# Moving the router-logits product and its PSUM evacuation to a different bank and an earlier place in the main loop

A Trainium2 kernel in raw Bass, reviewed for correctness before it was run.

## The reference

~~~python
import numpy as np
import jax
import jax.numpy as jnp
def _softmax(x, axis=-1):
    return jax.nn.softmax(x, axis=axis)
def _gelu(x):
    return jax.nn.gelu(x, approximate=True)
def _silu(x):
    return jax.nn.silu(x)
def _sigmoid(x):
    return jax.nn.sigmoid(x)
def _layernorm(x, axis=-1, eps=1e-05):
    m = jnp.mean(x, axis=axis, keepdims=True)
    v = jnp.var(x, axis=axis, keepdims=True)
    return (x - m) / jnp.sqrt(v + eps)
def _scatter_add(tgt, idx, src, axis=0):
    return tgt.at[idx].add(src)
def _segment_sum(src, seg, n):
    return jax.ops.segment_sum(src, seg, n)
kernel_name = 'mk_conv_attn_hybrid_d2_conv_nhwc256_r4_900e4d'
def setup_inputs(seed: int=0):
    np.random.seed(seed)
    _w = jnp.asarray
    def _rec_inputs():
        import jax
        import jax.numpy as jnp
        _gk = jax.random.key(seed)
        x = -8.268e-05 + 0.9999 * jax.random.normal(jax.random.fold_in(_gk, 1), (16, 56, 56, 64), jnp.float32)
        return x
    x = _rec_inputs()
    def _L0_conv_setup():
        import jax, jax.numpy as jnp
        import numpy as np
        EPS = 1e-05
        M_PER_GROUP = 16
        ITER_NUM = 5
        def _iter_norm_whiten(x, gamma, beta):
            B, H, W, C = x.shape
            g = C // M_PER_GROUP
            m = M_PER_GROUP
            N = B * H * W
            xt = jnp.transpose(x, (3, 0, 1, 2)).reshape(C, N)
            mu = jnp.mean(xt, axis=1, keepdims=True)
            f = xt - mu
            fg = f.reshape(g, m, N)
            cov = jnp.einsum('gmn,gkn->gmk', fg, fg) / (jnp.float32(N) - 1.0)
            eye = jnp.eye(m, dtype=x.dtype)
            cov = (1.0 - EPS) * cov + EPS * eye
            trace = jnp.trace(cov, axis1=1, axis2=2)[:, None, None]
            sigma = cov / trace
            P = jnp.broadcast_to(eye, (g, m, m))
            for _ in range(ITER_NUM):
                P = (3.0 * P - P @ P @ P @ sigma) / 2.0
            wm = P / jnp.sqrt(trace)
            f_hat = jnp.einsum('gmk,gkn->gmn', wm, fg).reshape(C, B, H, W)
            out = jnp.transpose(f_hat, (1, 2, 3, 0))
            return gamma * out + beta
        key = jax.random.key(seed)
        k1, = jax.random.split(key, 1)
        x = jax.random.normal(k1, (16, 56, 56, 64), dtype=jnp.float32)
        gamma = jnp.ones((1, 1, 1, 64), dtype=jnp.float32)
        beta = jnp.zeros((1, 1, 1, 64), dtype=jnp.float32)
        return {'x': x, 'gamma': gamma, 'beta': beta}
    _L0_conv_all = _L0_conv_setup()
    _L0_conv_in = {k: v for k, v in _L0_conv_all.items() if k in ('gamma', 'beta')}
    del _L0_conv_all
    def _L1_attn_setup():
        import jax, jax.numpy as jnp
        import numpy as np
        WINDOW = 16
        EPS = 1e-05
        key = jax.random.key(seed)
        k1, = jax.random.split(key, 1)
        x = jax.random.normal(k1, (2, 4096, 64), dtype=jnp.float32)
        gamma = jnp.ones((64,), dtype=jnp.float32)
        beta = jnp.zeros((64,), dtype=jnp.float32)
        return {'x': x, 'gamma': gamma, 'beta': beta}
    _L1_attn_all = _L1_attn_setup()
    _L1_attn_in = {k: v for k, v in _L1_attn_all.items() if k in ('gamma', 'beta')}
    del _L1_attn_all
    def _L1_ffn_setup():
        import jax, jax.numpy as jnp
        import numpy as np
        NUM_EXPERTS = 8
        TOP_K = 2
        B, S, D = (8, 2048, 64)
        def _moe(tokens, router_w, w1, b1, w2, b2):
            N = tokens.shape[0]
            E = router_w.shape[0]
            logits = tokens.astype(jnp.float32) @ router_w.astype(jnp.float32).T
            probs = jax.nn.softmax(logits, axis=-1)
            rw, re = jax.lax.top_k(probs, TOP_K)
            if TOP_K > 1:
                rw = rw / jnp.maximum(rw.sum(-1, keepdims=True), 1e-12)
            rw = rw.astype(tokens.dtype)
            combine = jnp.zeros((N, E), tokens.dtype).at[jnp.arange(N)[:, None], re].set(rw)
            out = tokens
            for e in range(E):
                h = jax.nn.gelu(tokens @ w1[e] + b1[e], approximate=False)
                y = h @ w2[e] + b2[e]
                out = out + combine[:, e:e + 1] * y
            return out
        key = jax.random.key(seed)
        ks = jax.random.split(key, 4)
        scale = 1.0 / np.sqrt(D).astype(np.float32)
        return {'input_embeddings': jax.random.normal(ks[0], (B, S, D), jnp.float32), 'router_w': jax.random.normal(ks[1], (NUM_EXPERTS, D), jnp.float32) * scale, 'w1': jax.random.normal(ks[2], (NUM_EXPERTS, D, D), jnp.float32) * scale, 'b1': jnp.zeros((NUM_EXPERTS, D), jnp.float32), 'w2': jax.random.normal(ks[3], (NUM_EXPERTS, D, D), jnp.float32) * scale, 'b2': jnp.zeros((NUM_EXPERTS, D), jnp.float32)}
    _L1_ffn_all = _L1_ffn_setup()
    _L1_ffn_in = {k: v for k, v in _L1_ffn_all.items() if k in ('router_w', 'w1', 'b1', 'w2', 'b2')}
    del _L1_ffn_all
    return {'x': x, 'L0_conv_gamma': _L0_conv_in['gamma'], 'L0_conv_beta': _L0_conv_in['beta'], 'L1_attn_gamma': _L1_attn_in['gamma'], 'L1_attn_beta': _L1_attn_in['beta'], 'L1_ffn_router_w': _L1_ffn_in['router_w'], 'L1_ffn_w1': _L1_ffn_in['w1'], 'L1_ffn_b1': _L1_ffn_in['b1'], 'L1_ffn_w2': _L1_ffn_in['w2'], 'L1_ffn_b2': _L1_ffn_in['b2']}
def reference(x, L0_conv_gamma, L0_conv_beta, L1_attn_gamma, L1_attn_beta, L1_ffn_router_w, L1_ffn_w1, L1_ffn_b1, L1_ffn_w2, L1_ffn_b2):
    import jax
    import jax.numpy as jnp
    def _L0_conv_ref(x, gamma, beta):
        import jax, jax.numpy as jnp
        import numpy as np
        EPS = 1e-05
        M_PER_GROUP = 16
        ITER_NUM = 5
        def _iter_norm_whiten(x, gamma, beta):
            B, H, W, C = x.shape
            g = C // M_PER_GROUP
            m = M_PER_GROUP
            N = B * H * W
            xt = jnp.transpose(x, (3, 0, 1, 2)).reshape(C, N)
            mu = jnp.mean(xt, axis=1, keepdims=True)
            f = xt - mu
            fg = f.reshape(g, m, N)
            cov = jnp.einsum('gmn,gkn->gmk', fg, fg) / (jnp.float32(N) - 1.0)
            eye = jnp.eye(m, dtype=x.dtype)
            cov = (1.0 - EPS) * cov + EPS * eye
            trace = jnp.trace(cov, axis1=1, axis2=2)[:, None, None]
            sigma = cov / trace
            P = jnp.broadcast_to(eye, (g, m, m))
            for _ in range(ITER_NUM):
                P = (3.0 * P - P @ P @ P @ sigma) / 2.0
            wm = P / jnp.sqrt(trace)
            f_hat = jnp.einsum('gmk,gkn->gmn', wm, fg).reshape(C, B, H, W)
            out = jnp.transpose(f_hat, (1, 2, 3, 0))
            return gamma * out + beta
        return _iter_norm_whiten(x, gamma, beta)
    def _L1_attn_ref(x, gamma, beta):
        import jax, jax.numpy as jnp
        import numpy as np
        WINDOW = 16
        EPS = 1e-05
        B, N, D = x.shape
        w = WINDOW
        W = 2 * w + 1
        scale = D ** (-0.5)
        kv_pad = jnp.pad(x, ((0, 0), (w, w), (0, 0)))
        idx = jnp.arange(N)[:, None] + jnp.arange(W)[None, :]
        windows = kv_pad[:, idx]
        scores = jnp.einsum('bnd,bnwd->bnw', x, windows) * scale
        attn = jax.nn.softmax(scores, axis=-1)
        out = jnp.einsum('bnw,bnwd->bnd', attn, windows)
        mu = jnp.mean(out, axis=-1, keepdims=True)
        var = jnp.var(out, axis=-1, keepdims=True)
        out = (out - mu) * jax.lax.rsqrt(var + EPS) * gamma + beta
        return out
    def _L1_ffn_ref(input_embeddings, router_w, w1, b1, w2, b2):
        import jax, jax.numpy as jnp
        import numpy as np
        NUM_EXPERTS = 8
        TOP_K = 2
        B, S, D = (8, 2048, 64)
        def _moe(tokens, router_w, w1, b1, w2, b2):
            N = tokens.shape[0]
            E = router_w.shape[0]
            logits = tokens.astype(jnp.float32) @ router_w.astype(jnp.float32).T
            probs = jax.nn.softmax(logits, axis=-1)
            rw, re = jax.lax.top_k(probs, TOP_K)
            if TOP_K > 1:
                rw = rw / jnp.maximum(rw.sum(-1, keepdims=True), 1e-12)
            rw = rw.astype(tokens.dtype)
            combine = jnp.zeros((N, E), tokens.dtype).at[jnp.arange(N)[:, None], re].set(rw)
            out = tokens
            for e in range(E):
                h = jax.nn.gelu(tokens @ w1[e] + b1[e], approximate=False)
                y = h @ w2[e] + b2[e]
                out = out + combine[:, e:e + 1] * y
            return out
        b, s, d = input_embeddings.shape
        tokens = input_embeddings.reshape(b * s, d)
        return _moe(tokens, router_w, w1, b1, w2, b2).reshape(b, s, d)
    def _gn(v, G=32, eps=1e-05):
        B_, H_, W_, C_ = v.shape
        g = v.reshape(B_, H_, W_, G, C_ // G)
        m = jnp.mean(g, axis=(1, 2, 4), keepdims=True)
        s = jnp.var(g, axis=(1, 2, 4), keepdims=True)
        return ((g - m) / jnp.sqrt(s + eps)).reshape(v.shape)
    def _ln_c(v, eps=1e-06):
        m = jnp.mean(v, axis=-1, keepdims=True)
        s = jnp.var(v, axis=-1, keepdims=True)
        return (v - m) / jnp.sqrt(s + eps)
    def _ln_t(v, eps=1e-05):
        m = jnp.mean(v, axis=-1, keepdims=True)
        s = jnp.var(v, axis=-1, keepdims=True)
        return (v - m) / jnp.sqrt(s + eps)
    def _to_tokens(v):
        B_, H_, W_, C_ = v.shape
        return v.reshape(B_, H_ * W_, C_)
    def _from_tokens(t, like):
        return t.reshape(like.shape)
    x = _L0_conv_ref(x, L0_conv_gamma, L0_conv_beta)
    t = _to_tokens(x)
    t = t + _L1_attn_ref(_ln_t(t), L1_attn_gamma, L1_attn_beta)
    t = t + _L1_ffn_ref(_ln_t(t), L1_ffn_router_w, L1_ffn_w1, L1_ffn_b1, L1_ffn_w2, L1_ffn_b2)
    x = _from_tokens(t, x)
    return x
_drawn_inputs = setup_inputs
def setup_inputs(seed=0):
    import zlib
    import numpy as np
    out = dict(_drawn_inputs(seed))
    spreads = {'L0_conv_gamma': (1.0, 0.2),
     'L0_conv_beta': (0.0, 0.1),
     'L1_attn_gamma': (1.0, 0.2),
     'L1_attn_beta': (0.0, 0.1),
     'L1_ffn_b1': (0.0, 0.505),
     'L1_ffn_b2': (0.0, 0.322)}
    factors = {}
    for name, (base, spread) in spreads.items():
        noise = np.random.default_rng([zlib.crc32(name.encode()), seed]).standard_normal(out[name].shape)
        drawn = base * np.exp(spread * noise) if base else spread * noise
        out[name] = jnp.asarray(drawn.astype(out[name].dtype))
    for name, factor in factors.items():
        out[name] = (out[name] * factor).astype(out[name].dtype)
    return out
~~~

## The kernel before

This version passed the check below.

Parts that the change does not touch are left out, as marked.

~~~python
import concourse.bass as bass
from concourse import mybir
from contextlib import ExitStack
H = 2
BLK = 64
NB = 7
CH = NB * BLK
C = 64
WIN = 16
KEYS = BLK + 2 * WIN
E = 8
PARTS = 3
CP = 32
M_GROUP = 16
ITERS = 5
EPS_W = 1e-5
EPS_LN = 1e-5
SLOT2 = [0, 1, 0, 1, 0, 1, 2]
SLOT3 = [0, 1, 2, 0, 1, 2, 3]
ROUTE_GEXP = 3
def hybrid_kernel(nc, x, g0, b0, g1, b1v, rw, w1, b1, w2, b2, k_eye, k_fold, k_group, k_block, k_band,
                  k_rank, k_sel, out):
    f32, bf16, f32r = mybir.dt.float32, mybir.dt.bfloat16, mybir.dt.float32r
    ALU, ACT, AX = mybir.AluOpType, mybir.ActivationFunctionType, mybir.AxisListType
    IMGS, HH, WW, _ = x.shape
    NP = IMGS // H
    TOK = HH * WW
    CPI = TOK // CH
    G = NP * CPI
    N = IMGS * TOK
    PTOK = H * TOK // 128
    assert CPI == 7 and G % 2 == 0 and PTOK * 128 == H * TOK
    SCALE = float(C) ** -0.5
# ... lines 34 to 37 left out
    spill = nc.dram_tensor("tn_spill", (G, 128, CH), f32).ap()
    ctx = ExitStack()
    with ctx:
        def sb(name, shape, dt=f32):
            return ctx.enter_context(nc.sbuf_tensor(name, shape, dt))
        def pb(name, shape):
            return ctx.enter_context(nc.psum_tensor(name, shape, f32))
        def sem(name):
            return ctx.enter_context(nc.semaphore(name))
# ... lines 47 to 55 left out
        white = sb("white", [128, H, C])
        router = sb("router", [128, H, E])
        neg_mean = sb("neg_mean", [128, 1])
        w1_hi = sb("w1_hi", [128, E * C], f32r)
# ... lines 60 to 65 left out
        ARENA = 9840
        arena = sb("arena", [128, ARENA])
        logits = sb("logits", [128, NB * CPI, E])
        def carve(at, shape, dt=f32, rows=128):
            n = 1
            for s in shape:
                n *= s
            assert at[0] + (n if dt != bf16 else n // 2) <= ARENA, (at, n)
            view = arena[0:rows, at[0]:at[0] + (n if dt != bf16 else (n + 1) // 2)]
            at[0] += n if dt != bf16 else (n + 1) // 2
            if dt != f32:
                view = view.bitcast(dt)
# ... lines 78 to 120 left out
        with nc.sbuf_tensor("yb", [128, 7, CH], f32) as yb:
# ... lines 122 to 130 left out
        tn_s = sb("tn_s", [128, 3, NB, C])
        tnt_s = sb("tnt_s", [128, 3, CH])
        st = sb("st", [128, 2, NB, 6])
        sm = sb("sm", [128, 10, 3, NB])
        top = sb("top", [128, 5, NB * CPI])
        p01 = pb("p01", [128, 2, 512])
        p2 = pb("p2", [128, 512])
        p34 = pb("p34", [128, 2, 512])
        p56 = pb("p56", [128, 2, 512])
# ... lines 140 to 144 left out
        s_x2 = [sem(f"x2_in{i}") for i in range(7)]
        s_xt, s_xts, s_y, s_ys, s_yb = sem("xt"), sem("xt_copied"), sem("y"), sem("y_copied"), sem("yb")
        s_v, s_w, s_ln, s_r, s_n = sem("norm_steps"), sem("norm_var"), sem("norm_log"), sem("norm_rsqrt"), sem("norm_newton")
        s_xc, s_xn = sem("y_centred"), sem("xn")
# ... lines 149 to 152 left out
        s_tc, s_tn = sem("t_centred"), sem("tn")
        s_res, s_tnt, s_tnts, s_l, s_ls = sem("resid"), sem("tn_t"), sem("tn_t_copied"), sem("logits"), sem("logits_copied")
        s_sp = [sem(f"spilled{i}") for i in range(3)]
        s_top, s_gap, s_gexp, s_comb = sem("top_steps"), sem("top_gap"), sem("top_exp"), sem("combined")
        s_td = [sem(f"tdup_in{i}") for i in range(2)]
        s_hi, s_lo, s_cs, s_cpt = sem("tn_hi"), sem("tn_lo"), sem("comb_steps"), sem("comb_parts")
# ... lines 159 to 162 left out
        def wait(eng, s, n):
            if not isinstance(n, int) or n > 0:
                eng.wait_ge(s, n)
        def walk(eng, step, period, chunks, skew):
            assert chunks % period == 0 and skew <= period
            for c in range(period):
                step(c, c, lambda d, c=c: d <= c)
            with eng.Fori(1, chunks // period) as i:
                for c in range(period):
                    step(i * period + c, c, lambda d: True)
            for c in range(skew):
                step(chunks + c, c, lambda d, c=c: d > c)
        def prv(c, d, n=7):
            return (c - d) % n
        def norms(has):
            lo = 0 if has(0) else 1 if has(3) else 2
            hi = 3 if has(4) else 2 if has(3) else 1
            return lo, hi
        def route_image(g, c):
            im = g // 7 - (1 if c == 6 else 2)
            return im if 0 <= im < NP and c != 5 else None
        blk = ctx.enter_context(nc.Block())
        @blk.sync
        def _(sp):
# ... lines 187 to 226 left out
            for k in range(3):
                spilled = sum(1 for c in range(7) if SLOT2[c] == k) * NP
                sp.wait_ge(s_sp[k], 16 * spilled)
            sp.wait_ge(s_s, G)
# ... lines 231 to 238 left out
        def _(pool):
            v = nc.gpsimd
            for dst, src in ((w1_f[0:64, :].rearrange("d (e f) -> d e f", e=E), w1.rearrange("e d f -> d e f")),
# ... lines 242 to 244 left out
                pool.dma_start(dst, src, allow_slow_non_contiguous=True).then_inc(s_weights, 16)
            v.memset(router[:, :, :], 0.0)
            v.memset(b2_f[:, 0:H * C], 0.0)
            v.memset(bet0_rows[:, :], 0.0)
# ... lines 249 to 253 left out
            for h in range(H):
                pool.dma_start(router[64 * h:64 * h + 64, h, :], rw.rearrange("e c -> c e"),
                               allow_slow_non_contiguous=True).then_inc(s_weights, 16)
                for p in range(PARTS):
# ... lines 258 to 273 left out
                r = slice(32 * p, 32 * p + 1)
                v.tensor_copy(bet0_rows[r, :].rearrange("p (b c) -> p b c", b=2),
                              b2_p[r, p, H * C:].unsqueeze(1).to_broadcast([1, 2, C])).then_inc(s_prep_pool, 1)
                n += 1
                pool.wait_ge(s_prep_pool, n)
            pool.wait_ge(s_prep, 1)
            for h in range(H):
                v.memset(qry[h], 0.0)
            v.memset(keys_t[:, 0, 0:WIN], 0.0)
            v.memset(keys_t[:, 6, WIN + CH:], 0.0).then_inc(s_zero, 1)
            def step(g, c, has):
                if has(5):
                    q, sl = g - 5, SLOT2[prv(c, 5)]
                    wait(pool, s_tn, q + 1)
                    v.tensor_tensor(resid[:, bass.ds(q * CH, CH)], t_s[:, sl].rearrange("p b c -> p (b c)"),
                                    tn_s[:, sl].rearrange("p b c -> p (b c)"), ALU.add).then_inc(s_res, 1)
                if has(2):
                    q = g - 2
                    wait(pool, s_p, q + 1)
                    pv = prob[:, :, :].rearrange("p h (b q) -> p (h b) q", b=NB)
                    v.tensor_tensor(pv, pv, band[:, :].unsqueeze(1).to_broadcast([KEYS, H * NB, BLK]),
                                    ALU.mult).then_inc(s_pm, 1)
                if has(3):
                    q, cq = g - 3, prv(c, 3)
                    sl = SLOT2[cq]
                    wait(pool, s_t, q + 1)
                    v.tensor_tensor(t_s[:, sl], t_s[:, sl], gam1[:, :].unsqueeze(1).to_broadcast([128, NB, C]),
                                    ALU.mult).then_inc(s_tp, 1)
                    wait(pool, s_tp, q + 1)
                    wait(pool, s_yb, q + 1)
                    v.tensor_tensor(t_s[:, sl], t_s[:, sl], yb[:, cq].rearrange("p (b c) -> p b c", b=NB),
                                    ALU.add).then_inc(s_t2, 1)
                if has(0):
                    wait(pool, s_xc, g + 1)
                    ybc = yb[:, c].rearrange("p (b c) -> p b c", b=NB)
                    v.tensor_tensor(ybc, ybc, bet1[:, :].unsqueeze(1).to_broadcast([128, NB, C]), ALU.add).then_inc(s_yb, 1)
            walk(pool, step, 7, G, 5)
            pool.wait_ge(s_s, G)
            v.memset(ct_s, 0.0)
            v.memset(cparts, 0.0).then_inc(s_zero, 1)
        @blk.scalar
        def _(act):
            a = nc.scalar
            a.preload_act_table_set("natural_log_exp_and_others")
            act.wait_ge(s_weights, 16 * (4 + H * (1 + PARTS)))
            a.activation(w1_hi[:, :], w1_f, ACT.Copy).then_inc(s_ca, 1)
            act.wait_ge(s_cd, 10)
            a.activation(small1[0:64, 3:4], small1[0:64, 0:1], ACT.Ln).then_inc(s_ca, 1)
            act.wait_ge(s_ca, 2)
            a.activation(small1[0:64, 4:5], small1[0:64, 3:4], ACT.Exp, scale=-0.5).then_inc(s_ca, 1)
            act.wait_ge(s_prep, 1)
            def step(g, c, has):
                if has(0):
                    wait(act, s_xt, g + 1)
                    wait(act, s_y, g)
                    a.activation(xt_s[:, :], p01[:, 0, 0:CH], ACT.Identity, bias=neg_mean[:, :]).then_inc(s_xts, 1)
                    wait(act, s_y, g + 1)
                    wait(act, s_t2, g - 6)
                    a.activation(yb[:, c, :], p01[:, 1, 0:CH], ACT.Copy).then_inc(s_ys, 1)
                if has(1):
                    q, cq = g - 1, prv(c, 1)
                    wait(act, s_xnt, q + 1)
                    wait(act, s_s, q - 1)
                    if isinstance(q, int) and q == 0:
                        act.wait_ge(s_zero, 2)
                    for h in range(H):
                        r = slice(64 * h, 64 * h + 64)
                        a.activation(qry[h][r, SLOT2[cq], :], p2[r, 0:CH], ACT.Copy)
                    if cq < 6:
                        a.activation(keys_t[:, cq + 1, 0:WIN], p2[:, CH - WIN:CH], ACT.Copy)
                    if cq > 0:
                        a.activation(keys_t[:, cq - 1, WIN + CH:], p2[:, 0:WIN], ACT.Copy)
                    a.activation(keys_t[:, cq, WIN:WIN + CH], p2[:, 0:CH], ACT.Copy).then_inc(s_xnts, 1)
                if has(3):
                    q = g - 3
                    wait(act, s_o, q + 1)
                    wait(act, s_w, g)
                    a.activation(sq[:, :, :], p7[:, 0:NB * (C + 1)].rearrange("p (b c) -> p b c", b=NB),
                                 ACT.Square).then_inc(s_sq, 1)
                if has(5):
                    q, sl = g - 5, SLOT2[prv(c, 5)]
                    wait(act, s_tnt, q + 1)
                    wait(act, s_l, q - 1)
                    if not isinstance(q, int) or q >= 2:
                        uses = sum(1 for k in range(prv(c, 5)) if SLOT2[k] == sl)
                        per = sum(1 for k in range(7) if SLOT2[k] == sl)
                        n = (q - prv(c, 5)) // 7 * per + uses if isinstance(q, int) else None
                        if n is None:
                            n = spill_count(q, prv(c, 5), per, uses)
                        wait(act, s_sp[sl], 16 * n)
                    a.activation(tnt_s[:, sl, :], p01[:, 0, 0:CH], ACT.Copy).then_inc(s_tnts, 1)
                    wait(act, s_tnts, q + 1)
                    act.dma_start(spill[q], tnt_s[:, sl, :]).then_inc(s_sp[sl], 16)
                im = image_routed(g, c)
                if c == ROUTE_GEXP and im is not None:
                    wait(act, s_gap, im + 1)
                    a.activation(top[:, 3, :], top[:, 2, :], ACT.Exp).then_inc(s_gexp, 1)
                lo, hi = norms(has)
                if lo < hi:
                    wait(act, s_w, g + 1)
                    a.activation(sm[:, 6, lo:hi, :], sm[:, 5, lo:hi, :], ACT.Ln).then_inc(s_ln, 1)
                    wait(act, s_ln, g + 1)
                    a.activation(sm[:, 7, lo:hi, :], sm[:, 6, lo:hi, :], ACT.Exp, scale=-0.5).then_inc(s_r, 1)
                if has(2):
                    q = g - 2
                    wait(act, s_vt, q + 1)
                    wait(act, s_o, q)
                    for k, (lo, n) in enumerate(((0, 4), (4, 3))):
                        last = a.activation(v_s[:, lo:lo + n, :, 0:C],
                                            p56[0:KEYS, k, 0:n * 128].rearrange("p (b h c) -> p b h c", b=n, h=H),
                                            ACT.Copy)
                    last.then_inc(s_vs, 1)
                    wait(act, s_s, q + 1)
                    a.activation(prob[:, :, :], p34[0:KEYS, :, 0:CH], ACT.Exp, scale=SCALE).then_inc(s_p, 1)
                if has(6):
                    q, cq = g - 6, prv(c, 6)
                    wait(act, s_l, q + 1)
                    if cq == 0:
                        before = q // 7 - 1 if isinstance(q, int) else cur["period"] - 1
                        if not isinstance(before, int) or before >= 0:
                            wait(act, s_top, before * 17 + 1)
                    a.activation(logits[:, cq * NB:(cq + 1) * NB, :], p01[:, 1, 0:NB * E].rearrange("p (b e) -> p b e", b=NB),
                                 ACT.Copy).then_inc(s_ls, 1)
            cur = {}
            def spill_count(q, cq, per, uses):
                return cur["i"](cq) * per + uses
            def image_routed(g, c):
                return route_image(g, c) if isinstance(g, int) else cur["period"] - (1 if c == 6 else 2)
            def walk_act():
                for g in range(14):
                    step(g, g % 7, lambda d, g=g: d <= g)
                with act.Fori(2, G // 7) as i:
                    for c in range(7):
                        cur["i"] = lambda cq, c=c: i if cq <= c else i - 1
                        cur["period"] = i
                        step(i * 7 + c, c, lambda d: True)
                for c in range(7):
                    step(G + c, c, lambda d, c=c: d > c)
            walk_act()
            def gelu(g, c, j):
                u = g * 4 + j
                wait(act, s_h, u + 1)
                wait(act, s_gm, u - 1)
                a.activation(hid[:, j % 2, :].rearrange("p (h n) -> p h n", h=H),
                             (p34 if j % 2 == 0 else p56)[:, :, 0:CH], ACT.Gelu, bias=b1_s[:, j:j + 1]).then_inc(s_g, 1)
            def high(g, c):
                if isinstance(g, int) and g >= G:
                    return
                n = cur["round"](g)
                wait(act, s_td[c], 32 * n)
                wait(act, s_h, 4 * (g - 1))
                a.activation(thl[:, c], tdup[:, c].rearrange("p (h n) -> p h n", h=H), ACT.Copy).then_inc(s_hi, 1)
            def step3(g, c, has, i):
                if has(0):
                    gelu(g, c, 0)
                    gelu(g, c, 1)
                if has(1):
                    wait(act, s_l2, 4 * g)
                    wait(act, s_tt, g - 1)
                    a.activation(y3, p2[:, 0:CH], ACT.Copy).then_inc(s_y3s, 1)
                if has(0):
                    gelu(g, c, 2)
                    if not (isinstance(g, int) and g + 1 >= G):
                        cur["round"] = lambda _: (i + 1 if c == 0 else i + 2)
                        high(g + 1, 1 - c)
                    gelu(g, c, 3)
            cur["round"] = lambda _: 1
            high(0, 0)
            step3(0, 0, lambda d: d <= 0, 0)
            act.wait_ge(s_gap, NP)
            a.activation(top[:, 3, :], top[:, 2, :], ACT.Exp).then_inc(s_gexp, 1)
            step3(1, 1, lambda d: d <= 1, 0)
            with act.Fori(1, G // 2 - 1) as i:
                step3(i * 2, 0, lambda d: True, i)
                step3(i * 2 + 1, 1, lambda d: True, i)
            step3(G - 2, 0, lambda d: True, G // 2 - 1)
            step3(G - 1, 1, lambda d: True, G // 2 - 1)
            step3(G, 0, lambda d: d > 0, G // 2)
        @blk.vector
        def _(dve):
# ... lines 454 to 471 left out
            dve.wait_ge(s_cp, 1)
            v.tensor_copy(scol, p2[:, C:C + 1])
            link(v.tensor_copy(srow, p2[:, 0:C]))
            v.tensor_scalar(neg_mean[:, :], scol, -1.0 / N, None, ALU.mult)
            link(v.tensor_scalar(outer, srow, scol, -1.0 / N, ALU.mult, ALU.mult))
            link(v.tensor_tensor(outer, outer, p2[:, 2 * C:3 * C], ALU.add))
            link(v.tensor_tensor(outer, outer, block, ALU.mult))
            link(v.scalar_tensor_tensor(covd[0:64], eye[0:64, 0:64], EPS_W, outer[0:64], ALU.mult, ALU.add))
# ... lines 480 to 487 left out
            for it in range(ITERS - 1):
                dve.wait_ge(s_cp, 3 + 2 * it)
                v.tensor_scalar(p15[0:64], psig[0:64, 0, :], 1.5, None, ALU.mult)
                link(v.tensor_copy(pq[0:64].rearrange("p a b -> p (a b)"), p2[0:64, 0:2 * C]))
                dve.wait_ge(s_cp, 4 + 2 * it)
                link(v.scalar_tensor_tensor(psig[0:64, 0, :], p7[0:64, 0:C], -0.5, p15[0:64], ALU.mult, ALU.add))
# ... lines 494 to 501 left out
            dve.wait_ge(s_zero, 1)
            v.tensor_copy(white[0:64, 0, :], p2[0:64, 0:C])
            dve.wait_ge(s_prep_pool, 3 * PARTS - 1)
            v.tensor_copy(white[64:128, 1, :], p2[64:128, 0:C]).then_inc(s_prep, 1)
            T = NB * CPI
            def route(im, k):
                if k == 12:
                    wait(dve, s_gexp, im + 1)
                else:
                    wait(dve, s_top, im * 17 + (k + 1 if k < 12 else k))
                val = pick[:, 2]
                r = 0 if k < 6 else 1
                def over_e(x):
                    return x.unsqueeze(2).to_broadcast([128, T, E])
# ... lines 516 to 540 left out
                if k == 17:
                    v.tensor_tensor(comb[:, bass.ds(im * (T * E), T * E)].rearrange("p (t e) -> p t e", e=E),
                                    pick[:, 0], pick[:, 1], ALU.add).then_inc(s_comb, 1)
                    return
                ins.then_inc(s_top, 1)
            def per_block(x):
                return x.unsqueeze(2).to_broadcast([128, NB, C])
            def step(g, c, has):
                lo, hi = norms(has)
                ybc = yb[:, c].rearrange("p (b c) -> p b c", b=NB)
                sl3, sl4 = SLOT2[prv(c, 3)], SLOT2[prv(c, 4)]
                ab = slice(0 if has(0) else 1, 2 if has(4) else 1)
                two = slice(0 if has(0) else 2, 3 if has(4) else 1, 2)
                if has(0):
                    wait(dve, s_ys, g + 1)
                    for b in range(NB):
                        last = v.bn_stats(st[:, 0, b, :], ybc[:, b, :])
# ... lines 558 to 579 left out
                if lo < hi:
                    wait(dve, s_v, g * 4 + 4)
                    v.tensor_scalar(sm[:, 5, two, :], sm[:, 4, two, :], 1.0 / C, EPS_LN, ALU.mult, ALU.add).then_inc(s_w, 1)
                im = route_image(g, c) if isinstance(g, int) else cur["period"] - (1 if c == 6 else 2)
                routed = None if im is None or c == 5 else 3 * ((c + 1) % 7)
                if routed is not None:
                    route(im, routed)
                    route(im, routed + 1)
# ... lines 588 to 606 left out
                if has(4):
                    wait(dve, s_res, g - 5)
                    wait(dve, s_tnt, g - 5)
                    v.tensor_tensor(tn_s[:, sl4], t_s[:, sl4], per_block(sm[:, 3, 2, :]), ALU.subtract).then_inc(s_tc, 1)
                if routed is not None:
                    route(im, routed + 2)
                if has(4):
                    wait(dve, s_tc, g - 3)
                    v.tensor_tensor(tn_s[:, sl4], tn_s[:, sl4], per_block(sm[:, 9, 2, :]), ALU.mult).then_inc(s_tn, 1)
                if has(6) and prv(c, 6) == 6:
                    wait(dve, s_ls, g - 5)
                    v.tensor_copy(pick[:, 2], logits[:, :, :]).then_inc(s_top, 1)
            cur = {}
            def walk_dve():
                for g in range(14):
                    step(g, g % 7, lambda d, g=g: d <= g)
                with dve.Fori(2, G // 7) as i:
                    cur["period"] = i
                    for c in range(7):
                        step(i * 7 + c, c, lambda d: True)
# ... lines 627 to 636 left out
            def parts_step(g, c, k):
                src = comb[:, bass.ds(g * (NB * E), NB * E)].rearrange("p (b e) -> p b e", b=NB)
                parts = cparts[:, c].rearrange("p (b k e) -> p k b e", b=NB, k=CP // E)
                if k == 0:
                    wait(dve, s_ct, g - 1)
                    v.tensor_scalar(parts[:, 0], src, 1.0, None, ALU.mult).then_inc(s_cs, 1)
                else:
                    wait(dve, s_cs, g * 4 + k)
                if k == 1:
# ... lines 646 to 652 left out
            def gate(g, c, j):
# ... lines 654 to 657 left out
                v.tensor_tensor(gated[:, j % 2, :].rearrange("p (h n) -> p h n", h=H),
                                hid[:, j % 2, :].rearrange("p (h n) -> p h n", h=H),
                                p01[:, :, 0:CH], ALU.mult).then_inc(s_gm, 1)
            def step3(g, c, has, more=True, routing=((), (), (), ())):
                if has(0):
# ... lines 663 to 678 left out
                elif has(1):
                    finish(g - 1, 1 - c)
            def finish(q, cq):
                wait(dve, s_tt, q + 1)
                stored(dve, q, cq)
                v.tensor_tensor(fin[:, cq, :], p7[:, 0:CH], resid[:, bass.ds(q * CH, CH)], ALU.add).then_inc(s_fin, 1)
            def stored(eng, q, cq):
                if isinstance(q, int):
                    wait(eng, s_out[cq], 32 * (q // 2))
                else:
                    wait(eng, s_out[cq], 32 * cur["fin"])
            low(0, 0)
            dve.wait_ge(s_comb, NP - 1)
# ... lines 692 to 699 left out
            with dve.Fori(2, G // 2 - 1) as i:
                cur["fin"] = i - 1
                step3(i * 2, 0, lambda d: True)
                cur["fin"] = i
                step3(i * 2 + 1, 1, lambda d: True)
            step3(G - 2, 0, lambda d: True)
            step3(G - 1, 1, lambda d: True, more=False)
            step3(G, 0, lambda d: d > 0, more=False)
        @blk.tensor
        def _(pe):
            t = nc.tensor
            for n in range(NP):
                pe.wait_ge(s_x1[n % 2], 16 * (n // 2 + 1))
                for k in range(PTOK):
                    hh = (n * PTOK + k) % 2
                    tile = x1[:, n % 2, k * C:(k + 1) * C]
                    last = t.matmul(p34[64 * hh:64 * hh + 64, 0, 0:C], tile, tile,
                                    start=(n * PTOK + k < 2), stop=(n * PTOK + k >= NP * PTOK - 2))
                last.then_inc(s_gram, 1)
            pe.wait_ge(s_const, 16 * 11)
            pe.wait_ge(s_zero, 1)
            pe.wait_ge(s_cd, 2)
            t.matmul(p2[:, 0:C], ones, colsum2[:, 0, :], start=True, stop=True)
            t.matmul(p2[:, C:C + 1], colsum2.rearrange("p a b -> p (a b)"), ones[:, 0:1], start=True, stop=True)
            t.matmul(p2[:, 2 * C:3 * C], fold, gram, start=True, stop=True).then_inc(s_cp, 1)
            pe.wait_ge(s_cd, 9)
            t.matmul(p7[0:64, 0:1], group, small1[0:64, 1:2], start=True, stop=True).then_inc(s_cp, 1)
            for it in range(ITERS - 1):
                pe.wait_ge(s_cd, 14 + 2 * it)
                t.matmul(p2[0:64, 0:2 * C], psig[0:64, 0, :], psig[0:64].rearrange("p a b -> p (a b)"),
                         start=True, stop=True).then_inc(s_cp, 1)
                pe.wait_ge(s_cd, 15 + 2 * it)
                t.matmul(p7[0:64, 0:C], pq[0:64, 0, :], pq[0:64, 1, :], start=True, stop=True).then_inc(s_cp, 1)
            pe.wait_ge(s_cd, 14 + 2 * (ITERS - 1) + 5)
            t.matmul(p2[:, 0:C], fold[0:64, :], rmat[0:64], start=True, stop=True).then_inc(s_cp, 1)
            pe.wait_ge(s_prep, 1)
            def flip(dst, src, weights, width=BLK, blocks=range(NB)):
                for b in blocks:
                    for h in range(H):
                        last = t.matmul(dst[64 * h:64 * h + 64, b * width:(b + 1) * width], src[:, b * BLK:(b + 1) * BLK],
                                        weights[:, h * width:(h + 1) * width], start=True, stop=True)
                return last
            def to_paired(dst, src):
                for b in range(NB // 2):
                    t.transpose(dst[:, b * 128:(b + 1) * 128], src[:, b * 128:(b + 1) * 128], eye[:, :])
                return flip(dst, src, eye, blocks=[NB - 1])
            def from_paired(dst, src, weights, width, bias=None):
                def product(region, stationary, moving, m):
                    if bias is not None:
                        t.matmul(region, ones_h[:, 0:m], bias[:, 0:m], start=True, stop=False)
                    return t.matmul(region, stationary, moving, start=bias is None, stop=True)
                for b in range(NB // 2):
                    product(dst[:, b * 2 * width:(b + 1) * 2 * width], src[:, b * 128:(b + 1) * 128], weights, 128)
                for h in range(H):
                    last = product(dst[64 * h:64 * h + 64, (NB - 1) * width:NB * width], src[:, (NB - 1) * BLK:CH],
                                   weights[:, h * width:(h + 1) * width], 64)
                return last
            def step(g, c, has):
                if has(0):
                    pe.wait_ge(s_x2[c], 32 * (g // 7 + 1) if isinstance(g, int) else 32 * (cur["i"] + 1))
                    wait(pe, s_tnts, g - 5)
                    to_paired(p01[:, 0], x2[:, SLOT3[c], :]).then_inc(s_xt, 1)
                    wait(pe, s_ls, g - 6)
                    wait(pe, s_xts, g + 1)
                    from_paired(p01[:, 1], xt_s[:, :], white[:, :, :].rearrange("p h c -> p (h c)"), C,
                                bias=bet0_rows).then_inc(s_y, 1)
                if has(1):
                    q = g - 1
                    wait(pe, s_xn, q + 1)
                    wait(pe, s_xnts, q)
                    flip(p2, xn_s[:, :, :].rearrange("p b c -> p (b c)"), eye).then_inc(s_xnt, 1)
                if has(3):
                    q = g - 3
                    wait(pe, s_pm, q + 1)
                    wait(pe, s_vs, q + 1)
                    wait(pe, s_t, q)
                    for b in range(NB):
                        for h in range(H):
                            last = t.matmul(p7[64 * h:64 * h + 64, b * (C + 1):(b + 1) * (C + 1)],
                                            prob[:, h, b * BLK:(b + 1) * BLK], v_s[:, b, h, :], start=True, stop=True)
                    last.then_inc(s_o, 1)
                if has(5):
                    q, sl = g - 5, SLOT2[prv(c, 5)]
                    wait(pe, s_tn, q + 1)
                    if has(0):
                        wait(pe, s_xts, g + 1)
                    else:
                        wait(pe, s_tnts, q)
                    to_paired(p01[:, 0], tn_s[:, sl].rearrange("p b c -> p (b c)")).then_inc(s_tnt, 1)
                if has(2):
                    q, cq = g - 2, prv(c, 2)
                    wait(pe, s_xnts, q + 2 if has(1) else q + 1)
                    wait(pe, s_vs, q)
                    for b in range(NB):
                        last = t.transpose(p56[0:KEYS, b // 4, (b % 4) * 128:(b % 4 + 1) * 128],
                                           keys_t[:, cq, b * BLK:b * BLK + KEYS], eye[:, :])
                    last.then_inc(s_vt, 1)
                    wait(pe, s_p, q)
                    for b in range(NB):
                        for lo, hi in ((0, BLK), (BLK, KEYS)):
                            for h in range(H):
                                last = t.matmul(p34[lo:hi, h, b * BLK:(b + 1) * BLK],
                                                keys_t[:, cq, b * BLK + lo:b * BLK + hi],
                                                qry[h][:, SLOT2[cq], b * BLK:(b + 1) * BLK], start=True, stop=True)
                    last.then_inc(s_s, 1)
                if has(6):
                    q, sl = g - 6, SLOT2[prv(c, 6)]
                    wait(pe, s_tnts, q + 1)
                    if has(0):
                        wait(pe, s_ys, g + 1)
                    else:
                        wait(pe, s_ls, q)
                    from_paired(p01[:, 1], tnt_s[:, sl, :], router[:, :, :].rearrange("p h e -> p (h e)"), E).then_inc(s_l, 1)
            cur = {}
            for c in range(7):
                step(c, c, lambda d, c=c: d <= c)
            with pe.Fori(1, G // 7) as i:
                cur["i"] = i
                for c in range(7):
                    step(i * 7 + c, c, lambda d: True)
            for c in range(7):
                step(G + c, c, lambda d, c=c: d > c)
            pe.wait_ge(s_p, G)
            pe.wait_ge(s_vs, G)
            pe.wait_ge(s_t, G)
            pe.wait_ge(s_ls, G)
            pe.wait_ge(s_xnts, G)
            def comb_t(g, c):
                wait(pe, s_cpt, g + 1)
                wait(pe, s_fin, g - 1)
                for b in range(NB // 2):
                    t.matmul(p7[0:H * CP, b * 128:(b + 1) * 128], cparts[:, c, 2 * b * CP:2 * (b + 1) * CP], eye_h[:, :],
                             start=True, stop=True)
                for h in range(H):
                    last = t.matmul(p7[CP * h:CP * h + CP, (NB - 1) * BLK:CH], cparts[:, c, (NB - 1) * CP:NB * CP],
                                    eye_h[:, 64 * h:64 * h + 64], start=True, stop=True)
                last.then_inc(s_ct, 1)
            def first_layer(g, c, j):
                u = g * 4 + j
                bank = p34 if j % 2 == 0 else p56
                if j == 0:
                    wait(pe, s_lo, g + 1)
                wait(pe, s_g, u - 1)
                for k, w in enumerate((w1_hi, w1_lo)):
                    for h in range(H):
                        last = t.matmul(bank[:, h, 0:CH], w[:, 128 * j:128 * (j + 1)], thl[:, c, h, :],
                                        start=(k == 0), stop=(k == 1))
                last.then_inc(s_h, 1)
            def spread(g, c, j):
                u = g * 4 + j
                if j == 0:
                    wait(pe, s_cts, g + 1)
                wait(pe, s_gm, u)
                for h in range(H):
                    last = t.matmul(p01[:, h, 0:CH], selector[:, (4 * h + j) * 128:(4 * h + j + 1) * 128],
                                    ct_s[:, c, :], start=True, stop=True)
                last.then_inc(s_c, 1)
            def second_layer(g, c, j):
                u = g * 4 + j
                if j == 0:
                    wait(pe, s_y3s, g)
                    for p in range(PARTS):
                        for h in range(H):
                            t.matmul(p2[64 * h:64 * h + 64, 0:CH], b2_p[:, p, C * h:C * h + C], ct_s[:, c, :],
                                     start=(p == 0), stop=False)
                wait(pe, s_gm, u + 1)
                for h in range(H):
                    last = t.matmul(p2[64 * h:64 * h + 64, 0:CH], w2_s[:, j, :], gated[:, j % 2, h * CH:(h + 1) * CH],
                                    start=False, stop=(j == 3))
                last.then_inc(s_l2, 1)
            def back(g, more):
                wait(pe, s_y3s, g + 1)
                wait(pe, s_cts, g + 2 if more else g + 1)
                wait(pe, s_fin, g)
                to_paired(p7, y3).then_inc(s_tt, 1)
            def step3(g, c, has, more=True):
                for j in range(4):
# ... lines 877 to 880 left out
                    if j < 2:
                        if has(1):
                            second_layer(g - 1, 1 - c, j + 2)
                    else:
                        if j == 2 and has(1):
                            back(g - 1, has(0))
# ... lines 887 to 899 left out
_INS = ['x', 'L0_conv_gamma', 'L0_conv_beta', 'L1_attn_gamma', 'L1_attn_beta', 'L1_ffn_router_w', 'L1_ffn_w1',
        'L1_ffn_b1', 'L1_ffn_w2', 'L1_ffn_b2']
def _constants(n_tokens):
# ... lines 903 to 906 left out
    block = np.tile(grp * f((1.0 - EPS_W) / (n_tokens - 1.0)), (2, 1))
# ... lines 908 to 914 left out
    return {"eye": np.eye(128, dtype=f), "fold": np.tile(eye64, (2, 2)), "group": grp, "block": block,
            "band": band, "rank": np.arange(E, 0, -1).astype(f), "sel": sel.reshape(128, -1)}
def kernel(**inputs):
# ... lines 918 to 926 left out
    for name, a in named.items():
        a = _np.ascontiguousarray(a)
        arrays[f"in_{name}_dram"] = a
        args.append(nc.dram_tensor(f"in_{name}_dram", a.shape, _mybir.dt.from_np(a.dtype), kind="ExternalInput").ap())
    args.append(nc.dram_tensor("out_0_dram", shape, _mybir.dt.float32, kind="ExternalOutput").ap())
# ... lines 932 to 935 left out
~~~

## The change

The router logits of chunk g-6 used to share PSUM bank `p01[:, 1]` with the whitened output of chunk g, so the two products had to take turns within a step. The change gives the logits the 64 unused columns at the end of `p2` and issues the product right after the x transpose, where the tensor engine would otherwise wait for the `xt_s` copy. The scalar engine evacuates the logits between the `xt_s` and `yb` copies. The whitening product then needs only the previous `yb` copy, through `wait(pe, s_ys, g)`.

~~~diff
--- before.py
+++ after.py
@@ -326,8 +326,18 @@
                 if has(0):
                     wait(act, s_xt, g + 1)
                     wait(act, s_y, g)
                     a.activation(xt_s[:, :], p01[:, 0, 0:CH], ACT.Identity, bias=neg_mean[:, :]).then_inc(s_xts, 1)
+                if has(6):
+                    q, cq = g - 6, prv(c, 6)
+                    wait(act, s_l, q + 1)
+                    if cq == 0:
+                        before = q // 7 - 1 if isinstance(q, int) else cur["period"] - 1
+                        if not isinstance(before, int) or before >= 0:
+                            wait(act, s_top, before * 17 + 1)
+                    a.activation(logits[:, cq * NB:(cq + 1) * NB, :], p2[:, CH:CH + NB * E].rearrange("p (b e) -> p b e", b=NB),
+                                 ACT.Copy).then_inc(s_ls, 1)
+                if has(0):
                     wait(act, s_y, g + 1)
                     wait(act, s_t2, g - 6)
                     a.activation(yb[:, c, :], p01[:, 1, 0:CH], ACT.Copy).then_inc(s_ys, 1)
                 if has(1):
@@ -384,17 +394,8 @@
                                             ACT.Copy)
                     last.then_inc(s_vs, 1)
                     wait(act, s_s, q + 1)
                     a.activation(prob[:, :, :], p34[0:KEYS, :, 0:CH], ACT.Exp, scale=SCALE).then_inc(s_p, 1)
-                if has(6):
-                    q, cq = g - 6, prv(c, 6)
-                    wait(act, s_l, q + 1)
-                    if cq == 0:
-                        before = q // 7 - 1 if isinstance(q, int) else cur["period"] - 1
-                        if not isinstance(before, int) or before >= 0:
-                            wait(act, s_top, before * 17 + 1)
-                    a.activation(logits[:, cq * NB:(cq + 1) * NB, :], p01[:, 1, 0:NB * E].rearrange("p (b e) -> p b e", b=NB),
-                                 ACT.Copy).then_inc(s_ls, 1)
             cur = {}
             def spill_count(q, cq, per, uses):
                 return cur["i"](cq) * per + uses
             def image_routed(g, c):
@@ -758,9 +759,15 @@
                 if has(0):
                     pe.wait_ge(s_x2[c], 32 * (g // 7 + 1) if isinstance(g, int) else 32 * (cur["i"] + 1))
                     wait(pe, s_tnts, g - 5)
                     to_paired(p01[:, 0], x2[:, SLOT3[c], :]).then_inc(s_xt, 1)
-                    wait(pe, s_ls, g - 6)
+                if has(6):
+                    q, sl = g - 6, SLOT2[prv(c, 6)]
+                    wait(pe, s_tnts, q + 1)
+                    wait(pe, s_ls, q)
+                    from_paired(p2[:, CH:], tnt_s[:, sl, :], router[:, :, :].rearrange("p h e -> p (h e)"), E).then_inc(s_l, 1)
+                if has(0):
+                    wait(pe, s_ys, g)
                     wait(pe, s_xts, g + 1)
                     from_paired(p01[:, 1], xt_s[:, :], white[:, :, :].rearrange("p h c -> p (h c)"), C,
                                 bias=bet0_rows).then_inc(s_y, 1)
                 if has(1):
@@ -801,16 +808,8 @@
                                 last = t.matmul(p34[lo:hi, h, b * BLK:(b + 1) * BLK],
                                                 keys_t[:, cq, b * BLK + lo:b * BLK + hi],
                                                 qry[h][:, SLOT2[cq], b * BLK:(b + 1) * BLK], start=True, stop=True)
                     last.then_inc(s_s, 1)
-                if has(6):
-                    q, sl = g - 6, SLOT2[prv(c, 6)]
-                    wait(pe, s_tnts, q + 1)
-                    if has(0):
-                        wait(pe, s_ys, g + 1)
-                    else:
-                        wait(pe, s_ls, q)
-                    from_paired(p01[:, 1], tnt_s[:, sl, :], router[:, :, :].rearrange("p h e -> p (h e)"), E).then_inc(s_l, 1)
             cur = {}
             for c in range(7):
                 step(c, c, lambda d, c=c: d <= c)
             with pe.Fori(1, G // 7) as i:
~~~

## The check

The check is the build for the chip, then a run in the instruction-level simulator with its race detector on. The run must end, and the outputs must be finite and agree with the reference within bounds. The ways it can end:

A. it passes
B. a data race: two accesses to the same memory (SBUF, PSUM or DRAM) that nothing orders, a PSUM bank conflict among them
C. a semaphore race: a wait that different increments can meet, or an increment or clear that is not ordered with a wait and can change what the wait sees
D. deadlock or hang: instructions wait on each other for ever, whether the build finds the cycle, the simulator stops, or the run times out
E. NaN or inf turns up in an output or on the way
F. wrong values: finite, but they differ from the reference by more than the check allows
G. a read of memory that was never written or still holds another tile's data, or an access out of bounds
H. the build refuses the kernel: no space, an operand or instruction that the hardware rules do not allow, or a check of the builder such as low-precision accumulation
I. the chip stops the program with an error

## The review, before the run

**Sizes.** `NP` = 8, `CPI` = 7, `G` = 56, `CH` = 448. The logits take `NB * E` = 56 columns, so `p2[:, CH:CH + NB * E]` covers columns 448 to 503 of a 512-column fp32 bank. It fits, and it shares no column with the flip, which uses 0 to 447.

**Bank p2, the place of least trust.** It now has two PE writers (`flip(p2, ...)` and the router product) and two sets of ACT reads (the `qry`/`keys_t` copies and the logits copy). The columns are disjoint, but the bank and all four quadrants are shared. The Trainium skill's PSUM page says that a TensorE write and a ScalarE read in one bank and quadrant collide even at disjoint columns, so order must hold per bank.

- Router product at step g after the `qry`/`keys_t` copies of step g-1: safe. In step g-1 the PE ran `wait(pe, s_xnts, q + 2 if has(1) else q + 1)` with q = g-3, so it saw `s_xnts` ≥ g-1.
- Router product after the previous logits read: safe, through `wait(pe, s_ls, q)`.
- Flip at step g after the logits read of step g: not ordered.
  - Before the flip the PE has waited on `s_tnts` ≥ g-5, `s_ls` ≥ g-6, `s_ys` ≥ g, `s_xts` ≥ g+1, `s_xn` ≥ g and `s_xnts` ≥ g-1.
  - The logits read of step g raises `s_ls` to g-5. ACT issues it after the `xt_s` copy and before the `yb` copy that raises `s_ys` to g+1. None of those waits covers it.
  - `s_xn` ≥ g appears to come from DVE step g-1 (those lines are left out, but the statistics row is consumed in its own step), so it carries nothing from ACT step g.

**Can the two really overlap?** In most steady steps the whitening product sits between `s_xts` and the flip, and the short logits copy probably ends first. Two cases lack that margin.
- At c = 6 (`cq == 0`) ACT also waits for `s_top`, raised at the end of DVE step g-1. The flip needs only the earlier `xn`.
- In drain step 56 `has(0)` is false. The PE issues the router product for q = 50, then goes straight to the flip for q = 55, which waits for `s_xn` ≥ 56 and `s_xnts` ≥ 55. `s_l` = 51 releases the ACT read of `p2` just as the flip may begin writing it. A `wait(pe, s_ls, g - 5)` before the flip is absent.

**Bank p01[:, 1].** Only the whitening product and the `yb` copy remain. `wait(pe, s_ys, g)` covers reuse, and at g = 0 it is skipped. Safe.

**Bank p01[:, 0].** Transposes still alternate through `s_tnts` and `s_xts`. Unchanged.

**has_written.** Router and flip products each use `start=True, stop=True`, so one start cannot destroy an open sum in `p2`. Safe.

**tnt_s slots.** ACT rewrites a slot after `wait(act, s_l, q - 1)`, and the shortest reuse distance in `SLOT2` is two chunks. Safe.

**logits buffer.** The overwrite guard `wait(act, s_top, before * 17 + 1)` moved with the copy. In the loop `cur["period"]` is set before `step`. DVE still waits `s_ls` ≥ g-5 before the pick copy. Safe.

**Deadlock.** The router product needs only ACT step g-1. The `s_top` wait needs the end of DVE step g-1, and no visible wait there needs ACT step g. Counts end at 56 for `s_l` and `s_ls`, as `pe.wait_ge(s_ls, G)` expects. No cycle found.

**Phase change.** The final waits on `s_ls` and `s_xnts` cover both uses of `p2` before the expert phase. Safe.

**Numerics.** The arithmetic and operands are the same, so the values are sound unless the collision damages them.

The remaining doubt is whether the detector judges PSUM per bank or only per byte.

A 0.24, B 0.69, C 0.01, D 0.02, E 0.01, F 0.01, G 0.01, H 0.01, I 0.00

Forecast: B.

## The result

The version failed with a data race.

~~~text
PsumBankConflict: PSUM bank conflict (core 0): PE WRITE(p2) and the earlier Activation READ(p2) both use PSUM bank 2, partitions 0-31, and nothing orders them: the earlier instruction is Activation instruction #70 and engine PE is only synchronized with Activation instructions through #69. Two engines may not access one 2048-byte PSUM bank within the same 32-partition quadrant at the same time, reads included and whether or not their bytes overlap (here partitions 0-127 on Activation and 0-63 on PE): the bank is one single-ported RAM per partition and the hardware does not arbitrate. On trn2 the NEFF runs to completion and NRT reports TRAINIUM_NC_ERROR_TYPE_PSUM_COLLISION (NRT_EXEC_COMPLETED_WITH_ERR, code 1004), a colliding read can return corrupted data and a colliding Activation or DVE write is mostly dropped; measured for every pairing of a PE write, an Activation read or write and a DVE read or write in one block, clean across quadrants and across banks. Order the two with a semaphore wait, or put them on different banks. (neuron-cc's scheduler fences such pairs, in a pass concourse does not run; Tile serializes the accesses to each PSUM bank.)
Prior Instruction I-700 : ACT Activation wait:S[logits]>=1 out=[dt.float32@logits_set:[[392, 128], [1, 56]]] in=[dt.float32@p2_set+448:[[512, 128], [1, 56]], 0, 1, 0] func=ActivationFunctionType.Copy  update:S[logits_copied]++1
Current Instruction I-4228 :  PE Matmult wait:S[xn_t_copied]>=5 out=[dt.float32@p2_set:[[512, 64], [1, 64]]] in=[dt.float32@eye_set:[[128, 128], [1, 64]], dt.float32@xn_s_set:[[448, 128], [1, 64]]] start_tensor_calc=True stop_tensor_calc=True tile_size=(128, 64) tile_position=(0, 0) 
~~~

## The repair

A later version passed the same check. Against the failing version:

~~~diff
--- before.py
+++ after.py
@@ -757,29 +757,31 @@
                 return last
             def step(g, c, has):
                 if has(0):
                     pe.wait_ge(s_x2[c], 32 * (g // 7 + 1) if isinstance(g, int) else 32 * (cur["i"] + 1))
                     wait(pe, s_tnts, g - 5)
                     to_paired(p01[:, 0], x2[:, SLOT3[c], :]).then_inc(s_xt, 1)
                 if has(6):
                     q, sl = g - 6, SLOT2[prv(c, 6)]
                     wait(pe, s_tnts, q + 1)
+                    wait(pe, s_xnts, min(g - 1, G) if isinstance(g, int) else g - 1)
                     wait(pe, s_ls, q)
                     from_paired(p2[:, CH:], tnt_s[:, sl, :], router[:, :, :].rearrange("p h e -> p (h e)"), E).then_inc(s_l, 1)
                 if has(0):
                     wait(pe, s_ys, g)
                     wait(pe, s_xts, g + 1)
                     from_paired(p01[:, 1], xt_s[:, :], white[:, :, :].rearrange("p h c -> p (h c)"), C,
                                 bias=bet0_rows).then_inc(s_y, 1)
                 if has(1):
                     q = g - 1
                     wait(pe, s_xn, q + 1)
                     wait(pe, s_xnts, q)
+                    wait(pe, s_ls, g - 5)
                     flip(p2, xn_s[:, :, :].rearrange("p b c -> p (b c)"), eye).then_inc(s_xnt, 1)
                 if has(3):
                     q = g - 3
                     wait(pe, s_pm, q + 1)
                     wait(pe, s_vs, q + 1)
                     wait(pe, s_t, q)
                     for b in range(NB):
                         for h in range(H):
                             last = t.matmul(p7[64 * h:64 * h + 64, b * (C + 1):(b + 1) * (C + 1)],
~~~

## Which parts matter

Each of these was run through the same check:

- only the part of the repair at lines 766 to 766 (from `wait(pe, s_ls, q)`) of the failing version: failed with a data race, as before
- only the part of the repair at lines 777 to 777 (from `flip(p2, xn_s[:, :, :].rearrange("p b c -> p (b c)"), eye).then_inc(s_`) of the failing version: passed the check

## Why

**The fault.** The change puts the router product in `p2[:, CH:]`, while `flip(p2, ...)` writes columns 0 to 447 of the same bank. On the scalar engine the logits copy now reads `p2[:, CH:CH + NB * E]`. No byte is shared, but the rule is per bank and 32-partition quadrant. The version before the change read the logits from `p01[:, 1]`, so this pair did not exist.

**Which trip the message shows.** The Activation read waits for `S[logits]>=1`. That is `wait(act, s_l, q + 1)` with q = 0, so g = 6. The PE matmul waits for `S[xn_t_copied]>=5`. That is `wait(pe, s_xnts, q)` with q = g - 1 = 5, so again g = 6. Step 6 is the first for which `has(6)` holds, and therefore the first with both accesses.

**Order of events in step 6.**
- On the PE: the x transpose, the router product (which raises `s_l` to 1), the whitening product, then the flip.
- On ACT: the `xt_s` copy, the logits read of `p2`, the `yb` copy.

Before the flip the PE has waited for `s_xts` ≥ 7 (`wait(pe, s_xts, g + 1)`), which covers the `xt_s` copy. It has also waited for `s_ys` ≥ 6 and `s_xnts` ≥ 5, both raised in ACT step 5. The logits read comes directly after the `xt_s` copy in ACT's stream. This agrees with the message: the PE is synchronized through #69, and the read is #70.

The only increments at or after the read are `s_ls` = 1 and what ACT raises later. The PE's nearest wait for any of them in the failing version comes after the flip. `wait(pe, s_ls, q)` guards the next router product, not the flip. The wait for `s_xn` also brings no knowledge of the read, since the detector finds none. The lines that raise `s_xn` are left out.

**The repair.** The line that removes the fault is `wait(pe, s_ls, g - 5)`, placed just before the flip. At step 6 it waits for 1, the value that the logits copy of q = 0 raises when it completes. In general the copy of q = g - 6 raises `s_ls` to g - 5, so the wait names exactly the read of the same step. It covers every step with both accesses, from 6 up to drain step 56, where it asks for 51. Run alone, this line passed. It is a real order between the two engines, so it cures the conflict and does not merely quiet the detector.

The other line, `wait(pe, s_xnts, min(g - 1, G) if isinstance(g, int) else g - 1)`, failed as before when run alone. It orders the router product after the `qry`/`keys_t` copies of the previous ACT step, which is the other direction of sharing. That order already held. PE step g - 1 executes `wait(pe, s_xnts, q + 2 if has(1) else q + 1)` with q = g - 3, which also asks for g - 1. In late drain steps `s_xnts` has already been awaited to its final 56. The line is redundant here.

**Not settled.** The message reports one pair and says that nothing orders it. It does not show that the two overlapped in time in step 6, nor which later steps would overlap. What the added wait costs in time was not run.

## On a chip

It could do harm wherever the flip really overlaps the logits read: the Trainium skill's PSUM page measures a TensorE write against a ScalarE read in one bank and quadrant, disjoint columns included, as a `PSUM_COLLISION` with status 1004, and finds wrong data in colliding reads, in a smaller share of the elements for smaller footprints. Here that could damage router logits. Whether the timing on a chip makes them overlap in any given step is not shown.

## The review in hindsight

The review was right, and the deciding step was the list of what the PE has waited for before the flip, set against the one value it needs: "The logits read of step g raises `s_ls` to g-5", followed by "None of those waits covers it." It also gave the line that the passing run confirms, `wait(pe, s_ls, g - 5)` before the flip. It correctly found the other direction already covered by the `s_xnts` wait of the previous step.

One part was not needed for the forecast. The review weighed how likely an overlap in time was, saying that "Two cases lack that margin", and pointed at the `s_top` wait and drain step 56. The detector asks for an order between the two. It reported step 6, the first step in which both accesses exist, where the PE still issues the whitening product before the flip and where `before` is -1, so that no `s_top` wait applies. The missing wait alone decided it. The remaining doubt, whether PSUM is judged per bank or per byte, is answered by the message: whether or not the bytes overlap.

## What to carry to other kernels

When a product moves into spare columns of a PSUM bank that is already in use, treat every old and new access to that bank as a pair to be ordered across engines, because disjoint columns do not make them independent. Check at least these two directions: new writer after old readers, and old writer after new readers. For each, write down the semaphore value that the reader raises and find a wait in front of the writer that covers it, directly or through another engine. An increment that comes earlier in the reader's stream, such as the copy just before it, does not cover the read.
